# A change to a kernel

A Trainium2 kernel in raw Bass. Each change is traced through the code before it is run; then its result is given, and at the end why.

## The inputs

The reference program's inputs, by name, type and shape:

~~~text
x: float32 [4, 256, 128]
ctx_768: float32 [4, 256, 96]
L0_xattn_wq1: float32 [128, 1024]
L0_xattn_wk1: float32 [128, 1024]
L0_xattn_wv1: float32 [128, 1024]
L0_xattn_wo1: float32 [1024, 128]
L0_xattn_bo1: float32 [128]
L0_xattn_g1: float32 [128]
L0_xattn_b1: float32 [128]
L0_xattn_wq2: float32 [128, 1024]
L0_xattn_wk2: float32 [96, 1024]
L0_xattn_wv2: float32 [96, 1024]
L0_xattn_wo2: float32 [1024, 128]
L0_xattn_bo2: float32 [128]
L0_xattn_g2: float32 [128]
L0_xattn_b2: float32 [128]
L0_xattn_w_ff1: float32 [128, 1024]
L0_xattn_b_ff1: float32 [1024]
L0_xattn_w_ff2: float32 [512, 128]
L0_xattn_b_ff2: float32 [128]
L0_xattn_g3: float32 [128]
L0_xattn_b3: float32 [128]
L1_xattn_Wq1: float32 [128, 1024]
L1_xattn_Wk1: float32 [128, 1024]
L1_xattn_Wv1: float32 [128, 1024]
L1_xattn_Wo1: float32 [1024, 128]
L1_xattn_bo1: float32 [128]
L1_xattn_Wq2: float32 [128, 1024]
L1_xattn_Wk2: float32 [96, 1024]
L1_xattn_Wv2: float32 [96, 1024]
L1_xattn_Wo2: float32 [1024, 128]
L1_xattn_bo2: float32 [128]
L1_xattn_Wp: float32 [128, 1024]
L1_xattn_bp: float32 [1024]
L1_xattn_W2: float32 [512, 128]
L1_xattn_b2: float32 [128]
L1_xattn_g1: float32 [128]
L1_xattn_be1: float32 [128]
L1_xattn_g2: float32 [128]
L1_xattn_be2: float32 [128]
L1_xattn_g3: float32 [128]
L1_xattn_be3: float32 [128]
~~~

## The kernel

This version passes the check below. Parts that the changes do not touch are left out, as marked.

~~~python
from contextlib import ExitStack
import concourse.bass as bass
from concourse import mybir
F32 = mybir.dt.float32
F32R = mybir.dt.float32r
I32 = mybir.dt.int32
ACT = mybir.ActivationFunctionType
ALU = mybir.AluOpType
AX = mybir.AxisListType
P = 128
EPS = 1e-5
RSQRT_MAGIC = 1597463007.0
NEWTON_STEPS = 3
LN_LINKS = 4 + 3 * NEWTON_STEPS + 3
def transformer_kernel(nc, x, ctx, wq, wk_self, wv_self, wk_cross, wv_cross, wo, w_up, w_down,
                       columns, rows, out):
    batches, seq, width = x.shape
    layers = w_up.shape[0]
    inner = wq.shape[2]
    ctx_width = ctx.shape[2]
    head_dim = 64
    pairs = inner // P
    tokens = batches * seq
    tiles = tokens // P
    halves = 2
    half = tokens // halves
    tiles_half = tiles // halves
    seq_tiles = seq // P
    units = batches * 2
# ... lines 30 to 32 left out
    v_chunks = tiles * inner // 512
    n_cols = columns.shape[1] // layers
    G = {"self": 0, "cross": 2, "mlp": 4}
    B_UP = 6
    ROW = {"self": 0, "cross": 1, "mlp": 2}
    ATT = {"self": 0, "cross": 1}
    LN = {"self": 0, "cross": 1, "mlp": 2}
    assert width == P and seq == 256 and tokens == 1024 and units == 8 and pairs == 8
    with ExitStack() as stack:
        def sb(name, shape, dt=F32):
            return stack.enter_context(nc.sbuf_tensor(name, shape, dt))
        def sem(name):
            return stack.enter_context(nc.semaphore(name))
        def bank(name):
            return stack.enter_context(nc.psum_tensor(name, [P, 512], F32))
        ident = sb("ident", [P, P])
# ... lines 49 to 76 left out
        qk_hi = [sb("q_hi", [P, tokens], F32R), sb("k_hi", [P, tokens], F32R)]
        qk_lo = [sb("q_lo", [P, tokens], F32R), sb("k_lo", [P, tokens], F32R)]
        v_sb = sb("v_sb", [P, tiles, inner])
        v_pair = sb("v_pair", [P, tiles, P])
        neg_max = sb("neg_max", [P, 4, seq_tiles])
        probs = sb("probs", [P, 4, seq_tiles, seq])
        row_sum = sb("row_sum", [P, 4, seq_tiles])
        inv_sum = sb("inv_sum", [P, 4, seq_tiles])
        probs_t = sb("probs_t", [P, 4, seq_tiles, seq])
        heads_t = sb("heads_t", [P, pairs, tokens])
# ... lines 87 to 89 left out
        score_bank = [bank("score0"), bank("score1")]
        turn_bank = [bank("turn0"), bank("turn1")]
        pv_bank = [bank("pv0"), bank("pv1")]
# ... lines 93 to 98 left out
        v_pair_copied = sem("v_pair_copied")
        zeroed, ident_ready = sem("zeroed"), sem("ident_ready")
        ctx_turned, ctx_hi_ready, ctx_ready = sem("ctx_turned"), sem("ctx_hi_ready"), sem("ctx_ready")
        wv_split, pair_split, w_up_split = sem("wv_split"), sem("pair_split"), sem("w_up_split")
# ... lines 103 to 107 left out
        v_out_act, v_out_dve = sem("v_out_act"), sem("v_out_dve")
        qk_hi_out, qk_lo_out = sem("qk_hi_out"), sem("qk_lo_out")
        scored, maxed, exped, turned = sem("scored"), sem("maxed"), sem("exped"), sem("turned")
        turned_out_dve, turned_out_act = sem("turned_out_dve"), sem("turned_out_act")
        pv_made, inverted, normed = sem("pv_made"), sem("inverted"), sem("normed")
        heads_out_done = sem("heads_out_done")
# ... lines 114 to 116 left out
        down_made = sem("down_made")
        def att_n(L, kind):
            return L * 2 + ATT[kind]
        def pair_n(L, kind, i):
            return L * (2 * pairs) + (ATT[kind] * pairs + i)
        def ln_n(L, kind, c):
            return L * (3 * halves) + (LN[kind] * halves + c)
        def half_cols(c):
            return slice(c * half, (c + 1) * half)
        def half_tiles(c):
            return range(c * tiles_half, (c + 1) * tiles_half)
        pool_held, pe_held, act_held, dve_held, sp_held = (
            sem("pool_held"), sem("pe_held"), sem("act_held"), sem("dve_held"), sem("sp_held"))
        def v_part(j):
            return v_sb[:, j // 2, (j % 2) * 512:(j % 2 + 1) * 512]
        block = stack.enter_context(nc.Block())
        @block.sync
        def _(sp):
            sp.dma_start(x_sb[:], x.rearrange("b (t p) d -> p (b t) d", p=P)).then_inc(x_loaded, 16)
            sp.dma_start(cols[:], columns).then_inc(cols_loaded, 16)
            sp.dma_start(ctx_rows[:], ctx.rearrange("b (t p) d -> p (b t) d", p=P)).then_inc(ctx_loaded, 16)
            def load_attention(L, kind):
                k_rows = P if kind == "self" else ctx_width
                wk, wv = (wk_self, wv_self) if kind == "self" else (wk_cross, wv_cross)
                n = att_n(L, kind)
                sp.wait_ge(wv_split, n + 1)
                sp.dma_start(wv_raw[0:k_rows, :], wv[bass.ds(L, 1)].rearrange("a p n -> (a p) n")
                             ).then_inc(wv_loaded, 16)
                sp.wait_ge(pair_split, n * pairs + 1)
                sp.dma_start(wq_raw[:], wq[bass.ds(n, 1)].rearrange("a p n -> (a p) n")
                             ).then_inc(wqk_loaded, 16)
                sp.dma_start(wk_raw[0:k_rows, :], wk[bass.ds(L, 1)].rearrange("a p n -> (a p) n")
                             ).then_inc(wqk_loaded, 16)
                sp.wait_ge(wo_used, n * halves + 1)
                sp.dma_start(wo_sb[:], wo[bass.ds(n, 1)].rearrange("a (i p) n -> p (a i) n", p=P)
                             ).then_inc(wo_loaded, 16)
            def copy_values(L, kind):
                n = att_n(L, kind)
                sp.wait_ge(v_out_act, (n + 1) * (v_chunks // 2))
                sp.wait_ge(v_out_dve, (n + 1) * (v_chunks // 2))
                sp.sem_inc(sp_held, 1)
                with sp.Fori(0, pairs) as i:
                    sp.wait_ge(pv_made, pair_n(L, kind, i) * batches + 1)
                    sp.dma_start(v_pair[:], v_sb[:, :, bass.ds(i * P, P)]).then_inc(v_pair_copied, 16)
            with sp.Fori(0, layers) as L:
                load_attention(L, "self")
                sp.wait_ge(w_up_split, L + 1)
                sp.dma_start(w_up_raw[:], w_up[bass.ds(L, 1)].rearrange("a p n -> (a p) n")
                             ).then_inc(w_up_loaded, 16)
                sp.wait_ge(w_down_used, L * halves + 1)
                sp.dma_start(w_down_sb[:], w_down[bass.ds(L, 1)].rearrange("a (f p) n -> p (a f) n", p=P)
                             ).then_inc(w_down_loaded, 16)
                copy_values(L, "self")
                load_attention(L, "cross")
                copy_values(L, "cross")
            sp.wait_ge(residual_done, layers * 3 * halves)
            sp.dma_start(out.rearrange("b (t p) d -> p (b t) d", p=P), x_sb[:]).then_inc(out_stored, 16)
            sp.wait_ge(out_stored, 16)
# ... lines 175 to 210 left out
            def attention(L, kind):
                k_rows = P if kind == "self" else ctx_width
                n = att_n(L, kind)
                pool.wait_ge(wv_loaded, (n + 1) * 16)
                pool.wait_ge(v_made, n * v_chunks + 1)
                pool.sem_inc(pool_held, 1)
                split(wv_hi[0:k_rows, :], wv_lo[0:k_rows, :], wv_raw[0:k_rows, :],
                      L * links_layer + ATT[kind] * links_att + 1, wv_split)
                pool.wait_ge(wqk_loaded, (n + 1) * 32)
                split_pair(L, kind, 0)
                for c in range(halves):
                    add_row(L, kind, c)
                with pool.Fori(1, pairs) as i:
                    split_pair(L, kind, i)
# ... lines 225 to 235 left out
        def _(pe):
            def product(out_ap, st, mv):
                nc.tensor.matmul(out_ap, st[1], mv[0], start=True, stop=False)
                nc.tensor.matmul(out_ap, st[0], mv[1], start=False, stop=False)
                return nc.tensor.matmul(out_ap, st[0], mv[0], start=False, stop=True)
            def turn_norm(L, kind, c):
                pe.wait_ge(ln_link, ln_n(L, kind, c) * LN_LINKS + LN_LINKS - 2)
                for j, t in enumerate(half_tiles(c)):
                    last = nc.tensor.transpose(proj_bank[c][:, j * P:(j + 1) * P], xn[:, t, :], ident[:])
                last.then_inc(ln_turned, 1)
            def project_v(L, kind, c):
                k_rows, s_hi, s_lo = (P, h_hi, h_lo) if kind == "self" else (ctx_width, ctx_hi, ctx_lo)
                n = att_n(L, kind)
                per = v_chunks // halves
                for j in range(c * per, (c + 1) * per):
                    t, part = j // 2, j % 2
                    if j >= 2:
                        pe.wait_ge((v_out_act, v_out_dve)[j % 2], n * (v_chunks // 2) + j // 2)
                    at, to = slice(t * P, (t + 1) * P), slice(part * 512, (part + 1) * 512)
                    product(turn_bank[j % 2][:],
                            (s_hi[0:k_rows, at], s_lo[0:k_rows, at]),
                            (wv_hi[0:k_rows, to], wv_lo[0:k_rows, to])).then_inc(v_made, 1)
            def project_qk(kind, which, c, to_bank):
                k_rows, s_hi, s_lo = (P, h_hi, h_lo) if which == 0 or kind == "self" else (ctx_width, ctx_hi, ctx_lo)
                at = half_cols(c)
                product(proj_bank[to_bank][:],
                        (wp_hi[0:k_rows, which, :], wp_lo[0:k_rows, which, :]),
                        (s_hi[0:k_rows, at], s_lo[0:k_rows, at])).then_inc(qk_made, 1)
            def pair_body(L, kind, i, last_pair):
                n = pair_n(L, kind, i)
                def score(u):
                    b, hh = u // 2, u % 2
                    if u == 0:
                        pe.wait_ge(qk_lo_out, n * 4 + 2)
                    if u == units // 2:
                        pe.wait_ge(qk_lo_out, n * 4 + 4)
                    if u >= 2:
                        pe.wait_ge(exped, n * units + u - 1)
                    head = slice(hh * head_dim, (hh + 1) * head_dim)
                    keys = slice(b * seq, (b + 1) * seq)
                    for s in range(seq_tiles):
                        qs = slice(b * seq + s * P, b * seq + (s + 1) * P)
                        m = product(score_bank[u % 2][:, s * seq:(s + 1) * seq],
                                    (qk_hi[0][head, qs], qk_lo[0][head, qs]),
                                    (qk_hi[1][head, keys], qk_lo[1][head, keys]))
                    m.then_inc(scored, 1)
                def turn(u):
                    pe.wait_ge(normed, n * units + u + 1)
                    if u >= 2:
                        pe.wait_ge((turned_out_dve, turned_out_act)[u % 2], n * (units // 2) + u // 2)
                    for kt in range(seq_tiles):
                        for s in range(seq_tiles):
                            m = nc.tensor.transpose(
                                turn_bank[u % 2][:, kt * seq + s * P:kt * seq + (s + 1) * P],
                                probs[:, u % 4, s, kt * P:(kt + 1) * P], ident[:])
                    m.then_inc(turned, 1)
                def weigh(b):
                    if b == 0:
                        pe.wait_ge(v_pair_copied, n * 16 + 16)
                    if b >= 2:
                        pe.wait_ge(heads_out_done, n * batches + b - 1)
                    pe.wait_ge(turned_out_dve, n * (units // 2) + b + 1)
                    pe.wait_ge(turned_out_act, n * (units // 2) + b + 1)
                    for kt in range(seq_tiles):
                        for hh in range(2):
                            head = slice(hh * head_dim, (hh + 1) * head_dim)
                            m = nc.tensor.matmul(pv_bank[b % 2][head, 0:seq],
                                                 v_pair[:, b * seq_tiles + kt, head],
                                                 probs_t[:, (2 * b + hh) % 4, kt, :],
                                                 start=(kt == 0), stop=(kt == seq_tiles - 1))
                    m.then_inc(pv_made, 1)
                for u in range(units):
                    score(u)
                    if u == 0:
                        pe.wait_ge(qk_lo_out, n * 4 + 1)
                        project_qk(kind, 0, 1, 0)
                    if u == 1:
                        pe.wait_ge(qk_lo_out, n * 4 + 2)
                        project_qk(kind, 1, 1, 1)
                    if u >= 3:
                        turn(u - 3)
                    if u == 5:
                        weigh(0)
                    if u == 7:
                        weigh(1)
                if last_pair:
                    turn(5)
                    turn(6)
                    weigh(2)
                    project_out(L, kind, 0, (0, 1))
                    turn(7)
                    project_out(L, kind, 0, (2, 3))
                    weigh(3)
                    project_out(L, kind, 1, (4, 5, 6, 7))
                    return
                pe.wait_ge(pair_split, n + 3)
                pe.wait_ge(qk_lo_out, n * 4 + 3)
                project_qk(kind, 0, 0, 0)
                turn(5)
                pe.wait_ge(qk_lo_out, n * 4 + 4)
                project_qk(kind, 1, 0, 1)
                turn(6)
                weigh(2)
                turn(7)
                weigh(3)
            def project_out(L, kind, c, some_tiles):
                if some_tiles[0] % tiles_half == 0:
                    pe.wait_ge(wo_loaded, (att_n(L, kind) + 1) * 16)
                done = some_tiles[-1] // seq_tiles + 1
                pe.wait_ge(heads_out_done, (pair_n(L, kind, pairs - 1)) * batches + done)
                for t in some_tiles:
                    j = t % tiles_half
                    for i in range(pairs):
                        m = nc.tensor.matmul(score_bank[c][:, j * P:(j + 1) * P],
                                             heads_t[:, i, t * P:(t + 1) * P], wo_sb[:, i, :],
                                             start=(i == 0), stop=(i == pairs - 1))
                if some_tiles[-1] % tiles_half == tiles_half - 1:
                    m.then_inc(wo_used, 1)
            def attention(L, kind):
                n = att_n(L, kind)
                turn_norm(L, kind, 0)
                pe.wait_ge(wv_split, n + 2)
                if kind == "self":
                    pe.wait_ge(h_ready, ln_n(L, kind, 0) + 1)
                project_v(L, kind, 0)
                turn_norm(L, kind, 1)
                pe.wait_ge(pair_split, n * pairs + 2)
                pe.wait_ge(h_ready, ln_n(L, kind, 0) + 1)
                project_qk(kind, 0, 0, 0)
                pe.wait_ge(h_ready, ln_n(L, kind, 1) + 1)
                project_qk(kind, 1, 0, 1)
                project_v(L, kind, 1)
                pe.wait_ge(v_out_act, (n + 1) * (v_chunks // 2))
                pe.wait_ge(v_out_dve, (n + 1) * (v_chunks // 2))
                pe.sem_inc(pe_held, 1)
                with pe.Fori(0, pairs - 1) as i:
                    pair_body(L, kind, i, False)
                pair_body(L, kind, pairs - 1, True)
# ... lines 374 to 409 left out
            for credit in (v_made, qk_made, wo_used, w_down_used, pv_made):
                nc.tensor.transpose(pv_bank[0][0:ctx_width, 0:P], ctx_rows[:, 0, :], ident[:]).then_inc(credit, 1)
            pe.wait_ge(ctx_ready, halves)
            with pe.Fori(0, layers) as L:
                attention(L, "self")
# ... lines 415 to 417 left out
        def _(act):
            def v_out(L, kind, c):
                n = att_n(L, kind)
                per = v_chunks // halves
                for j in range(c * per, (c + 1) * per, 2):
                    act.wait_ge(v_made, n * v_chunks + j + 2)
                    nc.scalar.activation(v_part(j), turn_bank[j % 2][:], ACT.Copy).then_inc(v_out_act, 1)
            def qk_high(n, j, which, c, from_bank):
                act.wait_ge(qk_made, n * 4 + j + 2)
                nc.scalar.activation(qk_hi[which][:, half_cols(c)], proj_bank[from_bank][:], ACT.Copy,
                                     scale=(scale, 1.0)[which]).then_inc(qk_hi_out, 1)
            def pair_body(L, kind, i, last_pair):
                n = pair_n(L, kind, i)
                def exponentials(u):
                    act.wait_ge(maxed, n * units + u + 1)
                    for s in range(seq_tiles):
                        m = nc.scalar.activation(probs[:, u % 4, s, :], score_bank[u % 2][:, s * seq:(s + 1) * seq],
                                                 ACT.Exp, bias=neg_max[:, u % 4, s:s + 1],
                                                 accum_out=row_sum[:, u % 4, s:s + 1])
                    m.then_inc(exped, 1)
                def turned_out(u):
                    act.wait_ge(turned, n * units + u + 1)
                    nc.scalar.activation(probs_t[:, u % 4, :, :].rearrange("p a b -> p (a b)"),
                                         turn_bank[1][:], ACT.Copy).then_inc(turned_out_act, 1)
                def heads_t_out(b):
                    act.wait_ge(pv_made, n * batches + b + 2)
                    act.sem_inc(act_held, 1)
                    nc.scalar.activation(heads_t[:, bass.ds(i, 1), b * seq:(b + 1) * seq].rearrange("p a b -> p (a b)"),
                                         pv_bank[b % 2][:, 0:seq], ACT.Copy).then_inc(heads_out_done, 1)
                for u in range(units):
                    if u >= 4 and u % 2 == 0:
                        turned_out(u - 3)
                    exponentials(u)
                    if u == 0:
                        qk_high(n, 2, 0, 1, 0)
                    if u == 1:
                        qk_high(n, 3, 1, 1, 1)
                    if u == 6:
                        heads_t_out(0)
                if last_pair:
                    heads_t_out(1)
                    turned_out(5)
                    heads_t_out(2)
                    turned_out(7)
                    heads_t_out(3)
                    return
                heads_t_out(1)
                qk_high(n, 4, 0, 0, 0)
                turned_out(5)
                qk_high(n, 5, 1, 0, 1)
                heads_t_out(2)
                turned_out(7)
                heads_t_out(3)
            def attention(L, kind):
                n = pair_n(L, kind, 0)
                v_out(L, kind, 0)
                qk_high(n, 0, 0, 0, 0)
                qk_high(n, 1, 1, 0, 1)
                v_out(L, kind, 1)
                with act.Fori(0, pairs - 1) as i:
                    pair_body(L, kind, i, False)
                pair_body(L, kind, pairs - 1, True)
            act.wait_ge(cols_loaded, 16)
            with act.Fori(0, layers) as L:
                attention(L, "self")
                attention(L, "cross")
                n = L * (halves * hidden_tiles)
                for j in range(halves * hidden_tiles):
                    f = j % hidden_tiles
                    act.wait_ge(gate_made, n + j + 1)
                    if j >= 2:
                        act.wait_ge(hidden_done, n + j - 1)
                    act.sem_inc(act_held, 1)
                    nc.scalar.activation(gate[:, j % 2, :], score_bank[j % 2][:], ACT.Gelu,
# ... lines 492 to 494 left out
        def _(dve):
# ... lines 496 to 526 left out
            def norm_parts(L, kind, c):
                n = ln_n(L, kind, c)
                at = half_cols(c)
                dve.wait_ge(ln_turned, n + 1)
                nc.vector.tensor_scalar(h_full[:, at], proj_bank[c][:],
                                        cols[:, bass.ds(L * n_cols + G[kind], 1)],
                                        cols[:, bass.ds(L * n_cols + G[kind] + 1, 1)],
                                        ALU.mult, ALU.add).then_inc(ln_link, 1)
                dve.wait_ge(ln_link, n * LN_LINKS + LN_LINKS - 1)
                nc.vector.tensor_copy(h_hi[:, at], h_full[:, at]).then_inc(ln_link, 1)
                dve.wait_ge(ln_link, n * LN_LINKS + LN_LINKS)
                nc.vector.tensor_tensor(h_lo[:, at], h_full[:, at], h_hi[:, at].bitcast(F32),
                                        ALU.subtract).then_inc(h_ready, 1)
            def residual(L, stage, c, from_bank):
                n = L * (3 * halves) + LN[stage] * halves + c
                dve.wait_ge(row_added, n + 1)
                at = half_tiles(c)
                rows_c = x_sb[:, at[0]:at[-1] + 1, :].rearrange("p t d -> p (t d)")
                nc.vector.tensor_tensor(rows_c, from_bank[:], rows_c, ALU.add).then_inc(residual_done, 1)
                return n + 1
            def v_out(L, kind, c):
                n = att_n(L, kind)
                per = v_chunks // halves
                for j in range(c * per + 1, (c + 1) * per, 2):
                    dve.wait_ge(v_made, n * v_chunks + j + 2)
                    nc.vector.tensor_copy(v_part(j), turn_bank[j % 2][:]).then_inc(v_out_dve, 1)
            def qk_low(n, j, which, c, from_bank):
                dve.wait_ge(qk_hi_out, n * 4 + j + 1)
                nc.vector.scalar_tensor_tensor(out=qk_lo[which][:, half_cols(c)], in0=proj_bank[from_bank][:],
                                               scalar=(scale, 1.0)[which],
                                               in1=qk_hi[which][:, half_cols(c)].bitcast(F32),
                                               op0=ALU.mult, op1=ALU.subtract).then_inc(qk_lo_out, 1)
            def pair_body(L, kind, i, last_pair):
                n = pair_n(L, kind, i)
                def maxima(u):
                    dve.wait_ge(scored, n * units + u + 1)
                    nc.vector.tensor_reduce(neg_max[:, u % 4, :],
                                            score_bank[u % 2][:].rearrange("p (s k) -> p s k", k=seq),
                                            AX.X, ALU.max, negate=True).then_inc(maxed, 1)
                def turned_out(u):
                    dve.wait_ge(turned, n * units + u + 1)
                    nc.vector.tensor_copy(probs_t[:, u % 4, :, :].rearrange("p a b -> p (a b)"),
                                          turn_bank[0][:]).then_inc(turned_out_dve, 1)
                def normalise(u):
                    dve.wait_ge(exped, n * units + u + 1)
                    nc.vector.reciprocal(inv_sum[:, u % 4, :], row_sum[:, u % 4, :]).then_inc(inverted, 1)
                    dve.wait_ge(inverted, n * units + u + 1)
                    for s in range(seq_tiles):
                        m = nc.vector.tensor_scalar(probs[:, u % 4, s, :], probs[:, u % 4, s, :],
                                                    inv_sum[:, u % 4, s:s + 1], None, ALU.mult)
                    m.then_inc(normed, 1)
                for u in range(units):
                    maxima(u)
                    if u == 1:
                        qk_low(n, 2, 0, 1, 0)
                    if u >= 1:
                        normalise(u - 1)
                    if u == 2:
                        qk_low(n, 3, 1, 1, 1)
                    if u >= 3 and u % 2 == 1:
                        turned_out(u - 3)
                if last_pair:
                    normalise(7)
                    turned_out(6)
                    return
                qk_low(n, 4, 0, 0, 0)
                normalise(7)
                qk_low(n, 5, 1, 0, 1)
                turned_out(6)
            def attention(L, kind):
                n = pair_n(L, kind, 0)
                norm_parts(L, kind, 0)
                if kind == "self":
                    norm_rows(L, kind, 1)
                    v_out(L, kind, 0)
                else:
                    sum_then_norm(L, "self", "cross", 1)
                    v_out(L, kind, 0)
                norm_parts(L, kind, 1)
                qk_low(n, 0, 0, 0, 0)
                qk_low(n, 1, 1, 0, 1)
                v_out(L, kind, 1)
                with dve.Fori(0, pairs - 1) as i:
                    pair_body(L, kind, i, False)
                pair_body(L, kind, pairs - 1, True)
            def sum_then_norm(L, stage, then, c):
                dve.wait_ge(wo_used, att_n(L, stage) * halves + c + 2)
                done = residual(L, stage, c, score_bank[c])
                dve.wait_ge(residual_done, done)
                norm_rows(L, then, c)
            dve.wait_ge(cols_loaded, 16)
            for c in range(halves):
                dve.wait_ge(ctx_turned, c + 1)
                at = half_cols(c)
                nc.vector.tensor_copy(ctx_hi[0:ctx_width, at], turn_bank[c][0:ctx_width, :]).then_inc(ctx_hi_ready, 1)
                dve.wait_ge(ctx_hi_ready, c + 1)
                nc.vector.tensor_tensor(ctx_lo[0:ctx_width, at], turn_bank[c][0:ctx_width, :],
# ... lines 624 to 649 left out
_NAMES = [
# ... lines 651 to 657 left out
def kernel(**inputs):
# ... lines 659 to 662 left out
    def layer(n, name):
        return _np.asarray(inputs[f"L{n}_xattn_{name}"])
# ... lines 665 to 688 left out
    args = [nc.dram_tensor(k, v.shape, _mybir.dt.from_np(v.dtype), kind="ExternalInput").ap()
            for k, v in arrays.items()]
    out = nc.dram_tensor("out_0_dram", tuple(inputs["x"].shape), _mybir.dt.float32, kind="ExternalOutput").ap()
# ... lines 692 to 695 left out
~~~

## The check

Each version is built for the chip and then run in the instruction-level simulator with its race detector on. The run must end, and the outputs must be finite and agree with the reference within bounds. A version can fail by a data race, a semaphore race, a deadlock, NaN or inf, wrong values, a read of memory that it has not written, or a refusal by the build. The simulator fills memory that was never written with NaN and refuses most reads of bytes that still belong to an earlier tile.

## Change 1, to the kernel above

~~~diff
--- before.py
+++ after.py
@@ -96,7 +96,7 @@
         wv_loaded, wqk_loaded, wo_loaded = sem("wv_loaded"), sem("wqk_loaded"), sem("wo_loaded")
         w_up_loaded, w_down_loaded = sem("w_up_loaded"), sem("w_down_loaded")
         out_stored = sem("out_stored")
-        v_pair_copied = sem("v_pair_copied")
+        v_pair_copied = [sem("v_pair_copied0"), sem("v_pair_copied1")]
         zeroed, ident_ready = sem("zeroed"), sem("ident_ready")
         ctx_turned, ctx_hi_ready, ctx_ready = sem("ctx_turned"), sem("ctx_hi_ready"), sem("ctx_ready")
         wv_split, pair_split, w_up_split = sem("wv_split"), sem("pair_split"), sem("w_up_split")
@@ -121,6 +121,11 @@
             return L * (2 * pairs) + (ATT[kind] * pairs + i)
         def ln_n(L, kind, c):
             return L * (3 * halves) + (LN[kind] * halves + c)
+        by_act, by_dve = (0, 2, 4, 6, 7), (1, 3, 5)
+        def turned_out_by(n, u):
+            if u in by_act:
+                return turned_out_act, n * len(by_act) + (by_act.index(u) + 1)
+            return turned_out_dve, n * len(by_dve) + (by_dve.index(u) + 1)
         def half_cols(c):
             return slice(c * half, (c + 1) * half)
         def half_tiles(c):
@@ -152,12 +157,22 @@
                              ).then_inc(wo_loaded, 16)
             def copy_values(L, kind):
                 n = att_n(L, kind)
+                def copy_half(i, c, weighed):
+                    sp.wait_ge(pv_made, weighed)
+                    at = half_tiles(c)
+                    at = slice(at[0], at[-1] + 1)
+                    sp.dma_start(v_pair[:, at, :], v_sb[:, at, bass.ds(i * P, P)]).then_inc(v_pair_copied[c], 16)
+                first = pair_n(L, kind, 0) * batches + 1
+                sp.wait_ge(v_out_act, (n * 2 + 1) * (v_chunks // 4))
+                sp.wait_ge(v_out_dve, (n * 2 + 1) * (v_chunks // 4))
+                copy_half(0, 0, first)
                 sp.wait_ge(v_out_act, (n + 1) * (v_chunks // 2))
                 sp.wait_ge(v_out_dve, (n + 1) * (v_chunks // 2))
-                sp.sem_inc(sp_held, 1)
-                with sp.Fori(0, pairs) as i:
-                    sp.wait_ge(pv_made, pair_n(L, kind, i) * batches + 1)
-                    sp.dma_start(v_pair[:], v_sb[:, :, bass.ds(i * P, P)]).then_inc(v_pair_copied, 16)
+                copy_half(0, 1, first)
+                with sp.Fori(1, pairs) as i:
+                    done = pair_n(L, kind, i) * batches + 1
+                    copy_half(i, 0, done - batches // 2)
+                    copy_half(i, 1, done)
             with sp.Fori(0, layers) as L:
                 load_attention(L, "self")
                 sp.wait_ge(w_up_split, L + 1)
@@ -243,11 +258,10 @@
                 for j, t in enumerate(half_tiles(c)):
                     last = nc.tensor.transpose(proj_bank[c][:, j * P:(j + 1) * P], xn[:, t, :], ident[:])
                 last.then_inc(ln_turned, 1)
-            def project_v(L, kind, c):
+            def project_v(L, kind, chunks):
                 k_rows, s_hi, s_lo = (P, h_hi, h_lo) if kind == "self" else (ctx_width, ctx_hi, ctx_lo)
                 n = att_n(L, kind)
-                per = v_chunks // halves
-                for j in range(c * per, (c + 1) * per):
+                for j in chunks:
                     t, part = j // 2, j % 2
                     if j >= 2:
                         pe.wait_ge((v_out_act, v_out_dve)[j % 2], n * (v_chunks // 2) + j // 2)
@@ -261,83 +275,101 @@
                 product(proj_bank[to_bank][:],
                         (wp_hi[0:k_rows, which, :], wp_lo[0:k_rows, which, :]),
                         (s_hi[0:k_rows, at], s_lo[0:k_rows, at])).then_inc(qk_made, 1)
-            def pair_body(L, kind, i, last_pair):
+            def score(n, u, has_prev):
+                b, hh = u // 2, u % 2
+                if u == 0:
+                    pe.wait_ge(qk_lo_out, n * 4 + 2)
+                if u == units // 2:
+                    pe.wait_ge(qk_lo_out, n * 4 + 4)
+                if u >= 2 or has_prev:
+                    pe.wait_ge(exped, n * units + (u - 1))
+                head = slice(hh * head_dim, (hh + 1) * head_dim)
+                keys = slice(b * seq, (b + 1) * seq)
+                for s in range(seq_tiles):
+                    qs = slice(b * seq + s * P, b * seq + (s + 1) * P)
+                    m = product(score_bank[u % 2][:, s * seq:(s + 1) * seq],
+                                (qk_hi[0][head, qs], qk_lo[0][head, qs]),
+                                (qk_hi[1][head, keys], qk_lo[1][head, keys]))
+                m.then_inc(scored, 1)
+            def turn(n, u, has_prev=True):
+                pe.wait_ge(normed, n * units + (u + 1))
+                if u >= 2:
+                    pe.wait_ge(*turned_out_by(n, u - 2))
+                elif u == 0 and has_prev:
+                    pe.wait_ge(*turned_out_by(n - 1, units - 2))
+                for kt in range(seq_tiles):
+                    for s in range(seq_tiles):
+                        m = nc.tensor.transpose(
+                            turn_bank[u % 2][:, kt * seq + s * P:kt * seq + (s + 1) * P],
+                            probs[:, u % 4, s, kt * P:(kt + 1) * P], ident[:])
+                m.then_inc(turned, 1)
+            def weigh(n, b):
+                if b % 2 == 0:
+                    pe.wait_ge(v_pair_copied[b // 2], (n + 1) * 16)
+                if b >= 2:
+                    pe.wait_ge(heads_out_done, n * batches + (b - 1))
+                pe.wait_ge(*turned_out_by(n, 2 * b))
+                pe.wait_ge(*turned_out_by(n, 2 * b + 1))
+                for kt in range(seq_tiles):
+                    for hh in range(2):
+                        head = slice(hh * head_dim, (hh + 1) * head_dim)
+                        m = nc.tensor.matmul(pv_bank[b % 2][head, 0:seq],
+                                             v_pair[:, b * seq_tiles + kt, head],
+                                             probs_t[:, (2 * b + hh) % 4, kt, :],
+                                             start=(kt == 0), stop=(kt == seq_tiles - 1))
+                m.then_inc(pv_made, 1)
+            def pair_body(L, kind, i, has_prev, has_next):
                 n = pair_n(L, kind, i)
-                def score(u):
-                    b, hh = u // 2, u % 2
-                    if u == 0:
-                        pe.wait_ge(qk_lo_out, n * 4 + 2)
-                    if u == units // 2:
-                        pe.wait_ge(qk_lo_out, n * 4 + 4)
-                    if u >= 2:
-                        pe.wait_ge(exped, n * units + u - 1)
-                    head = slice(hh * head_dim, (hh + 1) * head_dim)
-                    keys = slice(b * seq, (b + 1) * seq)
-                    for s in range(seq_tiles):
-                        qs = slice(b * seq + s * P, b * seq + (s + 1) * P)
-                        m = product(score_bank[u % 2][:, s * seq:(s + 1) * seq],
-                                    (qk_hi[0][head, qs], qk_lo[0][head, qs]),
-                                    (qk_hi[1][head, keys], qk_lo[1][head, keys]))
-                    m.then_inc(scored, 1)
-                def turn(u):
-                    pe.wait_ge(normed, n * units + u + 1)
-                    if u >= 2:
-                        pe.wait_ge((turned_out_dve, turned_out_act)[u % 2], n * (units // 2) + u // 2)
-                    for kt in range(seq_tiles):
-                        for s in range(seq_tiles):
-                            m = nc.tensor.transpose(
-                                turn_bank[u % 2][:, kt * seq + s * P:kt * seq + (s + 1) * P],
-                                probs[:, u % 4, s, kt * P:(kt + 1) * P], ident[:])
-                    m.then_inc(turned, 1)
-                def weigh(b):
-                    if b == 0:
-                        pe.wait_ge(v_pair_copied, n * 16 + 16)
-                    if b >= 2:
-                        pe.wait_ge(heads_out_done, n * batches + b - 1)
-                    pe.wait_ge(turned_out_dve, n * (units // 2) + b + 1)
-                    pe.wait_ge(turned_out_act, n * (units // 2) + b + 1)
-                    for kt in range(seq_tiles):
-                        for hh in range(2):
-                            head = slice(hh * head_dim, (hh + 1) * head_dim)
-                            m = nc.tensor.matmul(pv_bank[b % 2][head, 0:seq],
-                                                 v_pair[:, b * seq_tiles + kt, head],
-                                                 probs_t[:, (2 * b + hh) % 4, kt, :],
-                                                 start=(kt == 0), stop=(kt == seq_tiles - 1))
-                    m.then_inc(pv_made, 1)
-                for u in range(units):
-                    score(u)
-                    if u == 0:
-                        pe.wait_ge(qk_lo_out, n * 4 + 1)
-                        project_qk(kind, 0, 1, 0)
-                    if u == 1:
-                        pe.wait_ge(qk_lo_out, n * 4 + 2)
-                        project_qk(kind, 1, 1, 1)
-                    if u >= 3:
-                        turn(u - 3)
-                    if u == 5:
-                        weigh(0)
-                    if u == 7:
-                        weigh(1)
-                if last_pair:
-                    turn(5)
-                    turn(6)
-                    weigh(2)
-                    project_out(L, kind, 0, (0, 1))
-                    turn(7)
-                    project_out(L, kind, 0, (2, 3))
-                    weigh(3)
-                    project_out(L, kind, 1, (4, 5, 6, 7))
-                    return
-                pe.wait_ge(pair_split, n + 3)
-                pe.wait_ge(qk_lo_out, n * 4 + 3)
-                project_qk(kind, 0, 0, 0)
-                turn(5)
-                pe.wait_ge(qk_lo_out, n * 4 + 4)
-                project_qk(kind, 1, 0, 1)
-                turn(6)
-                weigh(2)
-                turn(7)
-                weigh(3)
+                score(n, 0, has_prev)
+                project_qk(kind, 0, 1, 0)
+                if has_prev:
+                    turn(n - 1, 5)
+                else:
+                    project_v(L, kind, range(v_chunks // 2, v_chunks // 2 + 4))
+                score(n, 1, has_prev)
+                project_qk(kind, 1, 1, 1)
+                if has_prev:
+                    turn(n - 1, 6)
+                else:
+                    project_v(L, kind, range(v_chunks // 2 + 4, v_chunks - 2))
+                score(n, 2, has_prev)
+                if has_prev:
+                    turn(n - 1, 7)
+                    weigh(n - 1, 2)
+                else:
+                    project_v(L, kind, range(v_chunks - 2, v_chunks))
+                score(n, 3, has_prev)
+                if not has_prev:
+                    pe.wait_ge(v_out_act, (att_n(L, kind) + 1) * (v_chunks // 2))
+                    pe.wait_ge(v_out_dve, (att_n(L, kind) + 1) * (v_chunks // 2))
+                turn(n, 0, has_prev)
+                if has_prev:
+                    weigh(n - 1, 3)
+                score(n, 4, has_prev)
+                if has_next:
+                    pe.wait_ge(pair_split, n + 3)
+                    project_qk(kind, 0, 0, 0)
+                turn(n, 1)
+                score(n, 5, has_prev)
+                if has_next:
+                    project_qk(kind, 1, 0, 1)
+                turn(n, 2)
+                score(n, 6, has_prev)
+                turn(n, 3)
+                weigh(n, 0)
+                score(n, 7, has_prev)
+                turn(n, 4)
+                weigh(n, 1)
+            def last_units(L, kind):
+                n = pair_n(L, kind, pairs - 1)
+                turn(n, 5)
+                project_out(L, kind, 0, (0, 1))
+                turn(n, 6)
+                weigh(n, 2)
+                turn(n, 7)
+                project_out(L, kind, 0, (2, 3))
+                weigh(n, 3)
+                project_out(L, kind, 1, (4, 5, 6, 7))
             def project_out(L, kind, c, some_tiles):
                 if some_tiles[0] % tiles_half == 0:
                     pe.wait_ge(wo_loaded, (att_n(L, kind) + 1) * 16)
@@ -357,20 +389,19 @@
                 pe.wait_ge(wv_split, n + 2)
                 if kind == "self":
                     pe.wait_ge(h_ready, ln_n(L, kind, 0) + 1)
-                project_v(L, kind, 0)
+                project_v(L, kind, range(0, v_chunks // 2))
                 turn_norm(L, kind, 1)
                 pe.wait_ge(pair_split, n * pairs + 2)
                 pe.wait_ge(h_ready, ln_n(L, kind, 0) + 1)
                 project_qk(kind, 0, 0, 0)
                 pe.wait_ge(h_ready, ln_n(L, kind, 1) + 1)
                 project_qk(kind, 1, 0, 1)
-                project_v(L, kind, 1)
-                pe.wait_ge(v_out_act, (n + 1) * (v_chunks // 2))
-                pe.wait_ge(v_out_dve, (n + 1) * (v_chunks // 2))
+                pair_body(L, kind, 0, False, True)
                 pe.sem_inc(pe_held, 1)
-                with pe.Fori(0, pairs - 1) as i:
-                    pair_body(L, kind, i, False)
-                pair_body(L, kind, pairs - 1, True)
+                with pe.Fori(1, pairs - 1) as i:
+                    pair_body(L, kind, i, True, True)
+                pair_body(L, kind, pairs - 1, True, False)
+                last_units(L, kind)
             def mlp(L):
                 n = L * (halves * hidden_tiles)
                 turn_norm(L, "mlp", 0)
@@ -416,67 +447,80 @@
                 mlp(L)
         @block.scalar
         def _(act):
-            def v_out(L, kind, c):
+            def v_out(L, kind, chunks):
                 n = att_n(L, kind)
-                per = v_chunks // halves
-                for j in range(c * per, (c + 1) * per, 2):
+                for j in chunks[::2]:
                     act.wait_ge(v_made, n * v_chunks + j + 2)
                     nc.scalar.activation(v_part(j), turn_bank[j % 2][:], ACT.Copy).then_inc(v_out_act, 1)
             def qk_high(n, j, which, c, from_bank):
                 act.wait_ge(qk_made, n * 4 + j + 2)
                 nc.scalar.activation(qk_hi[which][:, half_cols(c)], proj_bank[from_bank][:], ACT.Copy,
                                      scale=(scale, 1.0)[which]).then_inc(qk_hi_out, 1)
-            def pair_body(L, kind, i, last_pair):
+            def exponentials(n, u):
+                act.wait_ge(maxed, n * units + u + 1)
+                for s in range(seq_tiles):
+                    m = nc.scalar.activation(probs[:, u % 4, s, :], score_bank[u % 2][:, s * seq:(s + 1) * seq],
+                                             ACT.Exp, bias=neg_max[:, u % 4, s:s + 1],
+                                             accum_out=row_sum[:, u % 4, s:s + 1])
+                m.then_inc(exped, 1)
+            def turned_out(n, u):
+                act.wait_ge(turned, n * units + (u + 1))
+                nc.scalar.activation(probs_t[:, u % 4, :, :].rearrange("p a b -> p (a b)"),
+                                     turn_bank[u % 2][:], ACT.Copy).then_inc(turned_out_act, 1)
+            def heads_t_out(n, i, b):
+                act.wait_ge(pv_made, n * batches + (b + 2))
+                act.sem_inc(act_held, 1)
+                nc.scalar.activation(heads_t[:, bass.ds(i, 1), b * seq:(b + 1) * seq].rearrange("p a b -> p (a b)"),
+                                     pv_bank[b % 2][:, 0:seq], ACT.Copy).then_inc(heads_out_done, 1)
+            def pair_body(L, kind, i, has_prev, has_next):
                 n = pair_n(L, kind, i)
-                def exponentials(u):
-                    act.wait_ge(maxed, n * units + u + 1)
-                    for s in range(seq_tiles):
-                        m = nc.scalar.activation(probs[:, u % 4, s, :], score_bank[u % 2][:, s * seq:(s + 1) * seq],
-                                                 ACT.Exp, bias=neg_max[:, u % 4, s:s + 1],
-                                                 accum_out=row_sum[:, u % 4, s:s + 1])
-                    m.then_inc(exped, 1)
-                def turned_out(u):
-                    act.wait_ge(turned, n * units + u + 1)
-                    nc.scalar.activation(probs_t[:, u % 4, :, :].rearrange("p a b -> p (a b)"),
-                                         turn_bank[1][:], ACT.Copy).then_inc(turned_out_act, 1)
-                def heads_t_out(b):
-                    act.wait_ge(pv_made, n * batches + b + 2)
-                    act.sem_inc(act_held, 1)
-                    nc.scalar.activation(heads_t[:, bass.ds(i, 1), b * seq:(b + 1) * seq].rearrange("p a b -> p (a b)"),
-                                         pv_bank[b % 2][:, 0:seq], ACT.Copy).then_inc(heads_out_done, 1)
-                for u in range(units):
-                    if u >= 4 and u % 2 == 0:
-                        turned_out(u - 3)
-                    exponentials(u)
-                    if u == 0:
-                        qk_high(n, 2, 0, 1, 0)
-                    if u == 1:
-                        qk_high(n, 3, 1, 1, 1)
-                    if u == 6:
-                        heads_t_out(0)
-                if last_pair:
-                    heads_t_out(1)
-                    turned_out(5)
-                    heads_t_out(2)
-                    turned_out(7)
-                    heads_t_out(3)
-                    return
-                heads_t_out(1)
-                qk_high(n, 4, 0, 0, 0)
-                turned_out(5)
-                qk_high(n, 5, 1, 0, 1)
-                heads_t_out(2)
-                turned_out(7)
-                heads_t_out(3)
+                exponentials(n, 0)
+                qk_high(n, 2, 0, 1, 0)
+                if has_prev:
+                    turned_out(n - 1, 6)
+                else:
+                    v_out(L, kind, range(v_chunks // 2, v_chunks // 2 + 4))
+                exponentials(n, 1)
+                qk_high(n, 3, 1, 1, 1)
+                if has_prev:
+                    turned_out(n - 1, 7)
+                else:
+                    v_out(L, kind, range(v_chunks // 2 + 4, v_chunks - 2))
+                exponentials(n, 2)
+                if has_prev:
+                    heads_t_out(n - 1, i - 1, 2)
+                else:
+                    v_out(L, kind, range(v_chunks - 2, v_chunks))
+                turned_out(n, 0)
+                exponentials(n, 3)
+                if has_prev:
+                    heads_t_out(n - 1, i - 1, 3)
+                exponentials(n, 4)
+                if has_next:
+                    qk_high(n, 4, 0, 0, 0)
+                turned_out(n, 2)
+                exponentials(n, 5)
+                if has_next:
+                    qk_high(n, 5, 1, 0, 1)
+                exponentials(n, 6)
+                heads_t_out(n, i, 0)
+                turned_out(n, 4)
+                exponentials(n, 7)
+                heads_t_out(n, i, 1)
             def attention(L, kind):
                 n = pair_n(L, kind, 0)
-                v_out(L, kind, 0)
+                v_out(L, kind, range(0, v_chunks // 2))
                 qk_high(n, 0, 0, 0, 0)
                 qk_high(n, 1, 1, 0, 1)
-                v_out(L, kind, 1)
-                with act.Fori(0, pairs - 1) as i:
-                    pair_body(L, kind, i, False)
-                pair_body(L, kind, pairs - 1, True)
+                pair_body(L, kind, 0, False, True)
+                with act.Fori(1, pairs - 1) as i:
+                    pair_body(L, kind, i, True, True)
+                pair_body(L, kind, pairs - 1, True, False)
+                last = pair_n(L, kind, pairs - 1)
+                turned_out(last, 6)
+                heads_t_out(last, pairs - 1, 2)
+                turned_out(last, 7)
+                heads_t_out(last, pairs - 1, 3)
             act.wait_ge(cols_loaded, 16)
             with act.Fori(0, layers) as L:
                 attention(L, "self")
@@ -544,10 +588,9 @@
                 rows_c = x_sb[:, at[0]:at[-1] + 1, :].rearrange("p t d -> p (t d)")
                 nc.vector.tensor_tensor(rows_c, from_bank[:], rows_c, ALU.add).then_inc(residual_done, 1)
                 return n + 1
-            def v_out(L, kind, c):
+            def v_out(L, kind, chunks):
                 n = att_n(L, kind)
-                per = v_chunks // halves
-                for j in range(c * per + 1, (c + 1) * per, 2):
+                for j in chunks[1::2]:
                     dve.wait_ge(v_made, n * v_chunks + j + 2)
                     nc.vector.tensor_copy(v_part(j), turn_bank[j % 2][:]).then_inc(v_out_dve, 1)
             def qk_low(n, j, which, c, from_bank):
@@ -556,59 +599,76 @@
                                                scalar=(scale, 1.0)[which],
                                                in1=qk_hi[which][:, half_cols(c)].bitcast(F32),
                                                op0=ALU.mult, op1=ALU.subtract).then_inc(qk_lo_out, 1)
-            def pair_body(L, kind, i, last_pair):
+            def maxima(n, u):
+                dve.wait_ge(scored, n * units + u + 1)
+                nc.vector.tensor_reduce(neg_max[:, u % 4, :],
+                                        score_bank[u % 2][:].rearrange("p (s k) -> p s k", k=seq),
+                                        AX.X, ALU.max, negate=True).then_inc(maxed, 1)
+            def turned_out(n, u):
+                dve.wait_ge(turned, n * units + (u + 1))
+                nc.vector.tensor_copy(probs_t[:, u % 4, :, :].rearrange("p a b -> p (a b)"),
+                                      turn_bank[u % 2][:]).then_inc(turned_out_dve, 1)
+            def normalise(n, u):
+                dve.wait_ge(exped, n * units + (u + 1))
+                nc.vector.reciprocal(inv_sum[:, u % 4, :], row_sum[:, u % 4, :]).then_inc(inverted, 1)
+                dve.wait_ge(inverted, n * units + (u + 1))
+                for s in range(seq_tiles):
+                    m = nc.vector.tensor_scalar(probs[:, u % 4, s, :], probs[:, u % 4, s, :],
+                                                inv_sum[:, u % 4, s:s + 1], None, ALU.mult)
+                m.then_inc(normed, 1)
+            def pair_body(L, kind, i, has_prev, has_next):
                 n = pair_n(L, kind, i)
-                def maxima(u):
-                    dve.wait_ge(scored, n * units + u + 1)
-                    nc.vector.tensor_reduce(neg_max[:, u % 4, :],
-                                            score_bank[u % 2][:].rearrange("p (s k) -> p s k", k=seq),
-                                            AX.X, ALU.max, negate=True).then_inc(maxed, 1)
-                def turned_out(u):
-                    dve.wait_ge(turned, n * units + u + 1)
-                    nc.vector.tensor_copy(probs_t[:, u % 4, :, :].rearrange("p a b -> p (a b)"),
-                                          turn_bank[0][:]).then_inc(turned_out_dve, 1)
-                def normalise(u):
-                    dve.wait_ge(exped, n * units + u + 1)
-                    nc.vector.reciprocal(inv_sum[:, u % 4, :], row_sum[:, u % 4, :]).then_inc(inverted, 1)
-                    dve.wait_ge(inverted, n * units + u + 1)
-                    for s in range(seq_tiles):
-                        m = nc.vector.tensor_scalar(probs[:, u % 4, s, :], probs[:, u % 4, s, :],
-                                                    inv_sum[:, u % 4, s:s + 1], None, ALU.mult)
-                    m.then_inc(normed, 1)
-                for u in range(units):
-                    maxima(u)
-                    if u == 1:
-                        qk_low(n, 2, 0, 1, 0)
-                    if u >= 1:
-                        normalise(u - 1)
-                    if u == 2:
-                        qk_low(n, 3, 1, 1, 1)
-                    if u >= 3 and u % 2 == 1:
-                        turned_out(u - 3)
-                if last_pair:
-                    normalise(7)
-                    turned_out(6)
-                    return
-                qk_low(n, 4, 0, 0, 0)
-                normalise(7)
-                qk_low(n, 5, 1, 0, 1)
-                turned_out(6)
+                maxima(n, 0)
+                if has_prev:
+                    normalise(n - 1, 7)
+                    turned_out(n - 1, 5)
+                else:
+                    v_out(L, kind, range(v_chunks // 2, v_chunks // 2 + 4))
+                maxima(n, 1)
+                normalise(n, 0)
+                qk_low(n, 2, 0, 1, 0)
+                if not has_prev:
+                    v_out(L, kind, range(v_chunks // 2 + 4, v_chunks - 2))
+                maxima(n, 2)
+                normalise(n, 1)
+                qk_low(n, 3, 1, 1, 1)
+                if not has_prev:
+                    v_out(L, kind, range(v_chunks - 2, v_chunks))
+                maxima(n, 3)
+                normalise(n, 2)
+                maxima(n, 4)
+                normalise(n, 3)
+                turned_out(n, 1)
+                maxima(n, 5)
+                if has_next:
+                    qk_low(n, 4, 0, 0, 0)
+                normalise(n, 4)
+                maxima(n, 6)
+                if has_next:
+                    qk_low(n, 5, 1, 0, 1)
+                normalise(n, 5)
+                turned_out(n, 3)
+                maxima(n, 7)
+                normalise(n, 6)
             def attention(L, kind):
                 n = pair_n(L, kind, 0)
                 norm_parts(L, kind, 0)
                 if kind == "self":
                     norm_rows(L, kind, 1)
-                    v_out(L, kind, 0)
+                    v_out(L, kind, range(0, v_chunks // 2))
                 else:
                     sum_then_norm(L, "self", "cross", 1)
-                    v_out(L, kind, 0)
+                    v_out(L, kind, range(0, v_chunks // 2))
                 norm_parts(L, kind, 1)
                 qk_low(n, 0, 0, 0, 0)
                 qk_low(n, 1, 1, 0, 1)
-                v_out(L, kind, 1)
-                with dve.Fori(0, pairs - 1) as i:
-                    pair_body(L, kind, i, False)
-                pair_body(L, kind, pairs - 1, True)
+                pair_body(L, kind, 0, False, True)
+                with dve.Fori(1, pairs - 1) as i:
+                    pair_body(L, kind, i, True, True)
+                pair_body(L, kind, pairs - 1, True, False)
+                last = pair_n(L, kind, pairs - 1)
+                normalise(last, 7)
+                turned_out(last, 5)
             def sum_then_norm(L, stage, then, c):
                 dve.wait_ge(wo_used, att_n(L, stage) * halves + c + 2)
                 done = residual(L, stage, c, score_bank[c])
~~~

### Trace

1. Hunks in order.
 - `v_pair_copied` becomes two semaphores.
 - New `turned_out_by`: ACT evacuates units 0,2,4,6,7 and DVE 1,3,5.
 - SP copies `v_pair` in two halves, with pair 0 outside the loop. `sp_held` is no longer incremented.
 - `project_v` takes a chunk range.
 - The PE `pair_body` is rewritten so that turns 5-7 and weighs 2-3 of a pair run in the next body, and project_v's second half runs in pair 0. This touches `score_bank`, `turn_bank`, `pv_bank`, `proj_bank`, `probs` and `probs_t`.
 - PE `attention` peels pair 0 and adds `last_units`.
 - ACT and DVE are reordered to match.

2. Half copies. `v_chunks` = 8*1024/512 = 16. SP waits `(n * 2 + 1) * (v_chunks // 4)`, which is 8n+4. Each engine evacuates 4 of chunks 0..7, so tiles 0-3 of `v_sb` are written before `copy_half(0, 0, first)`. The second half waits 8n+8. Could a half be overwritten while still read? For pair m+1, `done - batches // 2` = 4(m+1)+1-2 = 4m+3. With the one credit on `pv_made`, that means weigh(m,1) is complete, and weighs 0 and 1 read `v_pair` tiles 0-3 only. Half 1 waits 4m+5, all four weighs. Each semaphore has one DMA in flight, because the weighs behind the next issue waited `(n + 1) * 16`. Both DMA sides are [128,4,128].

3. Evacuation counts. ACT issues prev 6, prev 7, then 0, 2, 4 per body: indices 4,5 then 1,2,3 of five per pair. DVE issues prev 5, then 1, 3, with indices 3, then 1, 2. For n=1, `turned_out_by(n - 1, 6)` gives 0*5+4 = 4, which ACT reaches at unit 6 of pair 0. The counts agree, and each semaphore has one incrementing engine.

4. `turn_bank`. turn(u≥2) waits for unit u-2, same bank. turn(0) waits for prev 6. turn(1) has no wait of its own: is prev 7 out of bank 1? `weigh(n - 1, 3)` stands between turn(0) and turn(1) and waits `turned_out_by(n, 7)`. In pair 0 the two v_out waits before `turn(n, 0, has_prev)` cover chunks 14 and 15. Chunks 0 and 1 of the next attention follow `last_units`' weigh(3), which waited for units 6 and 7.

5. `probs` and `probs_t`, four slots each. PE order in a middle body is s0, t5', s1, t6', s2, t7', w2', s3, t0, w3', s4, t1, s5, t2, s6, t3, w0, s7, t4, w1. exp(u) reuses the slot of u-4 and needs score(u). Turn 4' is before s0, t5' before s1, t6' before s2, t7' before s3, t0 before s4, t3 before s7. The Trainium skill's TensorE page states that MATMULs complete in program order, so score(u)'s increment implies that turn is complete. For `probs_t`, t4 follows w0, t6 follows w1, t0 follows w2', t2 follows w3'. No slot is rewritten early.

6. `score_bank` and the statistics. score(n,0) waits exped 8n-1, which is prev unit 6 on bank 0. score(n,1) waits 8n, prev unit 7. For u=2 it is 8n+1. `neg_max` slot u%4 is last read by exp(u-4), older than those waits. `row_sum` and `inv_sum` of u-4 are read before normed(u-4), which turn(u-4) waits for ahead of score(u). Pair 0 has no exped wait for u<2, yet score(0) waits `qk_lo_out` 4n+2, and DVE issues those after `sum_then_norm`, so the earlier residual read of bank 1 is behind it. In `last_units`, `project_out(L, kind, 0, (0, 1))` writes bank 0 after heads_out_done 4n+1; ACT runs exp6 before that copy. Tiles 4-7 wait 4n+4, after exp7.

7. Removed `qk_lo_out` waits around `project_qk`. The half-1 projections follow score(0), whose wait 4n+2 covers both old waits (4n+1 and 4n+2). The next pair's projections follow score(4), whose wait is 4n+4; the old ones were 4n+3 and 4n+4. Does the earlier half-0 rewrite hit operands of score 0-3? `qk_high(n, 4, ...)` waits qk_made 4n+6, made on PE after score 4. Score 4-7 read columns 512 and up. Half 1 is rewritten only after s0 of the following pair, past score 7. The bytes are free.

8. `pv_bank`. weigh(n,0) has no heads_out wait, and prev b=2 used bank 0. weigh(n,0) waits for ACT's turned_out(n,0), issued after `heads_t_out(n - 1, i - 1, 2)` on ACT, which the skill calls strict FIFO. weigh(n,1) waits turned_out(n,2), after the b=3 copy. weigh(2) and weigh(3) keep their explicit waits of 4n+1 and 4n+2.

9. Deadlock in pair 0, say n=0. s0, maxima0, exp0. PE does project_v 8..11: chunk 8 needs ACT 4, chunk 10 needs ACT 5 (chunk 8, after exp0 and qk_high 2, whose project_qk is already issued), chunk 11 needs DVE 5 (chunk 9). Then s1, with chunks 12 and 13 needing 6. s2 waits exped 1; chunks 14 and 15 need 7, from ACT after exp1 and DVE after normalise0 and qk_low 2. s3 waits exped 2; the v_out waits need ACT after exp2 and DVE after qk_low 3. All precede their needs. t0 needs normed 1, already issued.

10. Deadlock in a middle body. DVE turned_out(5') needs t5', which follows s0 and needs only normed 5' and turned_out 3' from the former body. ACT turned_out(6') needs t6', after s1, which needs exped of prev 7 only. ACT turned_out(7') needs t7' after s2, which needs exp0 and normalise(7'). w2' needs 4' and 5'. ACT turned_out(0) needs t0 after s3, which needs exp1. DVE turned_out(1) needs t1 after s4, needing exp2 and qk_low 3. ACT turned_out(2) needs t2 after s5 (exp3), and that stands before exp5. DVE turned_out(3) needs t3 after s6 (exp4). heads_t_out(0) needs w0 with units 0 and 1. turned_out(4) needs s7 (exp5). exp7 needs maxima7, which follows turned_out(3). No cycle.
 The `pair_split` n+3 wait is moved earlier; both of this pair's half-1 projections, the last readers of `wp_hi`, are issued before it. split_pair's body is left out, so its own wait is not seen.

11. Tail. t5 needs normed 6. t6 needs normed 7. w2 needs unit 5 from DVE, whose `normalise(last, 7)` then `turned_out(last, 5)` match. t7 needs normed 8 and unit 5. ACT's 6, b=2, 7, b=3 follow PE's order. project_out (2,3) waits 4n+2, given by heads_t_out(1) in the last body.

12. Operands. `v_out` slices pick even chunks for ACT and odd for DVE. Both engines may read PSUM. `bass.ds(i - 1, 1)` in the loop starts at i=1, so index 0, in bounds. No SBUF is added; one more semaphore is added, and `sp_held` is left idle.

13. No fault found. The riskiest access is weigh(n,0) writing `pv_bank[0]` without its own heads_out wait; `pe.wait_ge(*turned_out_by(n, 2 * b))` closes it through ACT's order. The residual risk lies in the unseen `split_pair` and in the builder's handling of the new register expressions. The forecast is a pass.

Verdict before the run: it passes the check (chance of passing: 86 in 100).

### Result

The version passed the check.

## Why change 1 passed

A near version failed with a semaphore race:

~~~text
SemaphoreRace: PE (I-756) waits for semaphore $110 v_pair_copied >= 16, which can be met by SP (I-108) (incremented it to 16) and also by SP (I-114) (incremented it to 32): on hardware the wait may pass after either.
~~~

From that version to this one:

~~~diff
--- before.py
+++ after.py
@@ -97,5 +97,5 @@
         w_up_loaded, w_down_loaded = sem("w_up_loaded"), sem("w_down_loaded")
         out_stored = sem("out_stored")
-        v_pair_copied = sem("v_pair_copied")
+        v_pair_copied = [sem("v_pair_copied0"), sem("v_pair_copied1")]
         zeroed, ident_ready = sem("zeroed"), sem("ident_ready")
         ctx_turned, ctx_hi_ready, ctx_ready = sem("ctx_turned"), sem("ctx_hi_ready"), sem("ctx_ready")
@@ -162,5 +162,5 @@
                     at = half_tiles(c)
                     at = slice(at[0], at[-1] + 1)
-                    sp.dma_start(v_pair[:, at, :], v_sb[:, at, bass.ds(i * P, P)]).then_inc(v_pair_copied, 16)
+                    sp.dma_start(v_pair[:, at, :], v_sb[:, at, bass.ds(i * P, P)]).then_inc(v_pair_copied[c], 16)
                 first = pair_n(L, kind, 0) * batches + 1
                 sp.wait_ge(v_out_act, (n * 2 + 1) * (v_chunks // 4))
@@ -306,5 +306,5 @@
             def weigh(n, b):
                 if b % 2 == 0:
-                    pe.wait_ge(v_pair_copied, n * 32 + (16 + b * 8))
+                    pe.wait_ge(v_pair_copied[b // 2], (n + 1) * 16)
                 if b >= 2:
                     pe.wait_ge(heads_out_done, n * batches + (b - 1))
~~~

It holds because each half copy of `v_pair` counts on its own semaphore. Of this change's new accesses, the most fragile is two DMAs in flight at once: `copy_half(0, 0, first)` and `copy_half(0, 1, first)` are issued with nothing between them that waits for the first to land.

In the near version both incremented `v_pair_copied`, and weigh(0) waited `n * 32 + (16 + b * 8)`, which is 16 at n=0, b=0. The message says that wait can be met by I-108 (to 16) and by I-114 (to 32). Only `copy_half` increments that semaphore, so these are the first two half copies.

The message states that the wait may pass after either. The Trainium skill's DMA page gives the reason: the engines of a DMA finish independently, so increments from a second DMA can fill the first's count. A chip could then read unlanded values (not run).

With `then_inc(v_pair_copied[c], 16)` and `pe.wait_ge(v_pair_copied[b // 2], (n + 1) * 16)`, one DMA per semaphore is outstanding. Inside the `Fori`, half 0 of pair m+1 is issued at `pv_made` 4m+3, after weigh(m,0) passed 16(m+1). Half 1 is issued at 4m+5, after weigh(m,2) passed the same count.

The trace in hindsight. The forecast was right. Step 2 decided it: 4m+3 and 4m+5 recount correctly, and its line on one DMA in flight per semaphore closes the fault that the near run shows.

Step 6 is false in "DVE issues those after `sum_then_norm`". Within `attention`, that holds for cross only; the self branch calls `norm_rows(L, kind, 1)`, and what frees `score_bank` before a self attention lies in left-out lines.

Step 13 ranks weigh(n,0) on `pv_bank[0]` as riskiest; the near run failed at the `v_pair_copied` wait instead.

Step 10 left `split_pair` open, and step 13 the builder's register expressions. The pass settles both for the checker only.

To carry over. When one DMA is split into halves that can be in flight together and are waited for separately, check that each half has its own semaphore. Then check that the next DMA on that semaphore is issued only after the consumer's wait for the previous one, or after the previous one's increments.
